# A change to a kernel

A Trainium2 kernel in Tile for eight cores. Each change is traced through the code before it is run; then its result is given, and at the end why.

## The inputs

From the reference program:

~~~python
kernel_name = 'mk_metaformer_d1_conv_nchw256_r4_f57372'
_drawn_inputs = setup_float32
def setup_float32(seed: int=0):
    np.random.seed(seed)
    _w = jnp.asarray
    def _rec_inputs():
        import jax
        import jax.numpy as jnp
        _gk = jax.random.key(0)
        x = -7.109e-05 + 0.9999 * jax.random.normal(jax.random.fold_in(_gk, 1), (16, 64, 32, 32), jnp.float32)
        return x
    x = _rec_inputs()
    def _L0_conv_setup():
        import jax, jax.numpy as jnp
        import numpy as np
        B, C, H, W_ = (16, 64, 32, 32)
        key = jax.random.key(0)
        k1, k2 = jax.random.split(key)
        x = jax.random.normal(k1, (B, C, H, W_), dtype=jnp.float32)
        Wm = jax.random.normal(k2, (C, C), dtype=jnp.float32) * (1.0 / np.sqrt(C))
        b = jnp.zeros((C,), dtype=jnp.float32)
        return {'x': x, 'W': Wm, 'b': b}
    _L0_conv_all = _L0_conv_setup()
    _L0_conv_in = {k: v for k, v in _L0_conv_all.items() if k in ('W', 'b')}
    del _L0_conv_all
    def _L0_ffn_setup():
        import math
        import jax, jax.numpy as jnp
        import numpy as np
        CAPACITY_FACTOR = 1.25
        key = jax.random.key(0)
        ks = jax.random.split(key, 5)
        B, L, D, F, E = (8, 2048, 64, 256, 8)
        h = jax.random.normal(ks[0], (B, L, D), dtype=jnp.float32)
        gate_w = jax.random.normal(ks[1], (D, E), dtype=jnp.float32) * 0.02
        gate_b = jnp.zeros((E,), dtype=jnp.float32)
        w1 = jax.random.normal(ks[2], (E, D, F), dtype=jnp.float32) * (1.0 / math.sqrt(D))
        b1 = jnp.zeros((E, F), dtype=jnp.float32)
        w2 = jax.random.normal(ks[3], (E, F, D), dtype=jnp.float32) * (1.0 / math.sqrt(F))
        b2 = jnp.zeros((E, D), dtype=jnp.float32)
        return {'h': h, 'gate_w': gate_w, 'gate_b': gate_b, 'w1': w1, 'b1': b1, 'w2': w2, 'b2': b2}
    _L0_ffn_all = _L0_ffn_setup()
    _L0_ffn_in = {k: v for k, v in _L0_ffn_all.items() if k in ('gate_w', 'gate_b', 'w1', 'b1', 'w2', 'b2')}
    del _L0_ffn_all
    return {'x': x, 'L0_conv_W': _L0_conv_in['W'], 'L0_conv_b': _L0_conv_in['b'], 'L0_ffn_gate_w': _L0_ffn_in['gate_w'], 'L0_ffn_gate_b': _L0_ffn_in['gate_b'], 'L0_ffn_w1': _L0_ffn_in['w1'], 'L0_ffn_b1': _L0_ffn_in['b1'], 'L0_ffn_w2': _L0_ffn_in['w2'], 'L0_ffn_b2': _L0_ffn_in['b2']}
def setup_float32(seed=0):
    import zlib
    import numpy as np
    out = dict(_drawn_inputs(seed))
    spreads = {'L0_conv_b': (0.0, 0.529),
     'L0_ffn_gate_b': (0.0, 0.1),
     'L0_ffn_b1': (0.0, 0.8),
     'L0_ffn_b2': (0.0, 0.8)}
    factors = {}
    for name, (base, spread) in spreads.items():
        noise = np.random.default_rng([zlib.crc32(name.encode()), seed]).standard_normal(out[name].shape)
        drawn = base * np.exp(spread * noise) if base else spread * noise
        out[name] = jnp.asarray(drawn.astype(out[name].dtype))
    for name, factor in factors.items():
        out[name] = (out[name] * factor).astype(out[name].dtype)
    return out
def setup_inputs():
    return {k: jnp.asarray(v).astype(jnp.bfloat16) for k, v in setup_float32(0).items()}
~~~

## The kernel

This version passes the check below.

~~~python
import numpy as np
import ml_dtypes
from concourse import mybir, bass
from concourse.libnrt import (
    PhysicalAddress,
    get_dma_mask_from_physical,
    logical_to_physical_core_id,
)
CAP = 2560.0
def input_shard_spec():
    return {"x": (("core_a", "core_b", "hbm"), None, None, None)}
def _consts():
    I64 = np.eye(64)
    J64 = np.ones((64, 64))
    C = I64 - J64 / 64.0
    Z = np.zeros((64, 64))
    cm = np.block([[C, Z], [Z, C]])
    dup0 = np.block([[C, C], [Z, Z]])
    dup1 = np.block([[Z, Z], [C, C]])
    blk = np.block([[J64, Z], [Z, J64]]) / 64.0
    ident = np.eye(128)
    p = np.arange(128)
    tri = (p[:, None] < p[None, :]).astype(np.float64)
    e = p % 8
    s = (p // 8 % 2) * 8 + p // 16
    trs = ((s[:, None] < s[None, :]) & (e[:, None] == e[None, :])).astype(np.float64)
    etot = (e[:, None] == np.arange(8)[None, :]).astype(np.float64)
    blk2 = np.zeros((128, 2))
    blk2[:64, 0] = 1 / 64.0
    blk2[64:, 1] = 1 / 64.0
    bm16 = np.zeros((128, 16))
    bm16[:64, :8] = 1
    bm16[64:, 8:] = 1
    sums = np.block([[Z, I64, Z], [Z, I64, Z]])
    sel = np.zeros((16, 2, 4, 128))
    for b in range(2):
        for j in range(4):
            for l in range(2):
                sel[b * 8 + 2 * j + l, b, j, l * 64:(l + 1) * 64] = 1.0
    sel = sel.reshape(16, 1024)
    ramp = np.tile(np.arange(8, 0, -1)[None, :], (128, 1))
    ones = np.ones((128, 1))
    dI = np.concatenate([I64, I64], axis=0)
    a = np.concatenate([cm, dI, blk2, bm16, blk, ident, ramp, ones, dup0, dup1], axis=1)
    b = np.concatenate([tri, trs, etot, sums], axis=1)
    bf = ml_dtypes.bfloat16
    return a.astype(bf), b.astype(bf), sel.astype(bf)
def kernel(tc, ins, outs):
    nc = tc.nc
    bf = mybir.dt.bfloat16
    f32 = mybir.dt.float32
    ALU = mybir.AluOpType
    ACT = mybir.ActivationFunctionType
    AX = mybir.AxisListType
    V, S, G, T = nc.vector, nc.scalar, nc.gpsimd, nc.tensor
    ca_np, cb_np, sel_np = _consts()
    ca_d = nc.inline_tensor(ca_np, name="ca")
    cb_d = nc.inline_tensor(cb_np, name="cb")
    sel_d = nc.inline_tensor(sel_np, name="sel")
    lt = np.zeros((8, 64), np.float32)
    for r in range(8):
        lt[r, : 8 * r] = 1.0
    lt_d = nc.inline_tensor(lt, name="lt")
    with (
        tc.sbuf_pool(name="sbuf", bufs=1) as sb,
        tc.psum_pool(name="ps", bufs=1) as pp,
        tc.tile_pool(name="dr", bufs=1, space=bass.MemoryType.DRAM) as dr,
    ):
        def tl(name, shape, dt=bf):
            return sb.tile(shape, dt, name=name)
        cnt = [0]
        def bank(b, shape, dt=f32):
            cnt[0] += 1
            return pp.tile(shape, dt, name=f"b{b}_{cnt[0]}", offset=b * 2048)
        ENG = mybir.EngineType
        with tc.manual_schedule(engines={ENG.PE, ENG.Activation, ENG.DVE, ENG.Pool, ENG.SP}):
            _body(tc, ins, outs, tl, bank, pp, dr, ca_d, cb_d, sel_d, lt_d, ca_np.shape[1], cb_np.shape[1])
def _body(tc, ins, outs, tl, bank, pp, dr, ca_d, cb_d, sel_d, lt_d, NA, NB):
    nc = tc.nc
    bf = mybir.dt.bfloat16
    f32 = mybir.dt.float32
    ALU = mybir.AluOpType
    ACT = mybir.ActivationFunctionType
    AX = mybir.AxisListType
    V, S, G, T = nc.vector, nc.scalar, nc.gpsimd, nc.tensor
    HS = (0, 1)
    def mm(out, lhsT, rhs, start=True, stop=True):
        T.matmul(out, lhsT, rhs, start=start, stop=stop)
    def tt(out, in0, in1, op):
        V.tensor_tensor(out=out, in0=in0, in1=in1, op=op)
    xsrc = ins["x"][:, :, :, :].rearrange("b c h w -> (b c) (h w)")
    x = [tl(f"x{h}", [128, 512]) for h in HS]
    NC = 210
    ca = tl("ca_sb", [128, NA - NC])
    cmt = tl("cmt", [128, NC])
    cb = tl("cb_sb", [128, NB])
    wg = tl("wg", [64, 73])
    gbb = tl("gbb", [128, 8])
    b1r = tl("b1r", [8, 256])
    sel = tl("sel_sb", [16, 1024])
    b2p = tl("b2p", [128, 128])
    oti = [tl(f"oti{h}", [128, 512]) for h in HS]
    w1 = tl("w1", [128, 4, 256])
    w2 = tl("w2", [128, 2, 8, 64])
    ltm = tl("ltm", [1, 64], f32)
    land = [tl(f"land{q}", [128, 8, 256]) for q in range(5)]
    W, gw = ins["L0_conv_W"], ins["L0_ffn_gate_w"]
    cbv = ins["L0_conv_b"][:].rearrange("(c o) -> c o", o=1)
    b1, b2 = ins["L0_ffn_b1"], ins["L0_ffn_b2"]
    nc.sync.dma_start(out=cmt[:], in_=ca_d[:, 0:NC])
    nc.scalar.dma_start(out=x[0][:], in_=xsrc[:, 0:512])
    S.preload_act_table_set("natural_log_exp_and_others")
    nc.gpsimd.dma_start(out=wg[:, 64:65], in_=cbv)
    nc.sync.dma_start(out=wg[:, 0:64], in_=W[:, :])
    nc.gpsimd.dma_start(out=wg[:, 65:73], in_=gw[:, :])
    nc.sync.dma_start(out=x[1][:], in_=xsrc[:, 512:1024])
    nc.gpsimd.dma_start(out=gbb[:], in_=ins["L0_ffn_gate_b"][:].rearrange("(o e) -> o e", o=1).broadcast_to([128, 8]))
    nc.sync.dma_start(out=ca[:], in_=ca_d[:, NC:NA])
    G.memset(oti[0][:], 0.0)
    G.memset(b2p[:], 0.0)
    G.memset(oti[1][:], 0.0)
    nc.sync.dma_start(out=w1[:], in_=ins["L0_ffn_w1"][:, :, :].rearrange("(j l) c f -> (l c) j f", l=2))
    nc.sync.dma_start(out=b1r[:], in_=b1[:, :])
    nc.sync.dma_start(out=sel[:], in_=sel_d[:, :])
    nc.sync.dma_start(out=cb[:], in_=cb_d[:, :])
    for k in range(2):
        nc.sync.dma_start(out=w2[:, k], in_=ins["L0_ffn_w2"][:, k * 128:(k + 1) * 128, :].rearrange("e f d -> f e d"))
    for b in range(2):
        nc.sync.dma_start(out=b2p[16 + 8 * b:24 + 8 * b, 64 * b:64 * b + 64], in_=b2[:, :])
    pid = nc.sync.partition_id()
    nc.sync.dma_start(out=ltm[:], in_=lt_d[bass.ds(pid, 1), :])
    otd = [dr.tile([2, 2, 8, 256], bf, name=f"otd{h}") for h in HS]
    def cutter(t):
        o = [0]
        def cut(n):
            a = t[:, o[0]:o[0] + n]
            o[0] += n
            return a
        return cut
    cut = cutter(cmt)
    cm, dI, blk2, bm16 = [cut(n) for n in (128, 64, 2, 16)]
    cut = cutter(ca)
    blk, ident, ramp, ones1, dup = [cut(n) for n in (128, 128, 8, 1, 256)]
    cut = cutter(cb)
    tri, trs, etot, sums = [cut(n) for n in (128, 128, 8, 192)]
    wt = tl("wt", [128, 256])
    V.memset(wt[:], 0.0)
    e6 = tl("e6", [128, 1], f32)
    V.memset(e6[:], 1e-6)
    e5 = tl("e5", [128, 1], f32)
    V.memset(e5[:], 1e-5)
    onesf = tl("onesf", [1, 128], f32)
    V.memset(onesf[:], 1.0)
    cmf = tl("cmf", [128, 128], f32)
    PH = [slice(64 * b, 64 * b + 64) for b in range(2)]
    XC = [bank(h, [128, 512]) for h in HS]
    sq = [tl(f"sq{h}", [128, 512]) for h in HS]
    wbs = {}
    def warm(bk, n, c=128):
        if bk not in wbs:
            wbs[bk] = bank(bk, [128, 256])
        for _ in range(n):
            mm(wbs[bk][:, 0:c], wt[:, 0:128], wt[:, 0:c])
    warm(3, 11, 256)
    warm(3, 1, 200)
    xr = bank(5, [128, 64])
    dW = bank(6, [128, 64])
    nbp = bank(4, [128, 1])
    gwp = bank(7, [128, 8])
    for b in range(2):
        mm(xr[PH[b]], x[0][PH[b], 0:1].broadcast_to([64, 64]), cm[PH[b], PH[b]])
    for b in range(2):
        mm(dW[PH[b]], dI[0:64], wg[:, 0:64])
    for b in range(2):
        mm(nbp[PH[b]], dI[0:64], wg[:, 64:65])
    for b in range(2):
        mm(gwp[PH[b]], cm[0:64, 0:64], wg[:, 65:73])
    for h in HS:
        mm(XC[h][:], cm, x[h][:])
    Ws = tl("Ws", [128, 64], f32)
    V.tensor_copy(out=Ws[:], in_=dW[:])
    zj = tl("zj", [128, 2, 64], f32)
    gs = tl("gs", [128, 8], f32)
    vz, zn, rs0, eg, g, lz, nb, eg1 = [gs[:, k:k + 1] for k in range(8)]
    S.activation(zj[:, 0], xr[:], ACT.Square, scale=0.125, accum_out=vz)
    S.activation(lz, vz, ACT.Ln, bias=e6[:])
    S.activation(rs0, lz, ACT.Exp, scale=-0.5)
    V.tensor_scalar(out=nb, in0=nbp[:], scalar1=-1.0, scalar2=None, op0=ALU.mult)
    V.scalar_tensor_tensor(out=zj[:, 1], in0=xr[:], scalar=-1.0, in1=Ws[:], op0=ALU.mult, op1=ALU.mult, accum_out=zn)
    S.activation(eg, zn, ACT.Exp, scale=rs0, bias=nb)
    for h in HS:
        S.activation(sq[h][:], XC[h][:], ACT.Square)
    gwc = tl("gwc", [128, 18], f32)
    gwh = tl("gwh", [128, 2, 16])
    gbf = tl("gbf", [128, 8], f32)
    V.tensor_copy(out=gwc[:, 16:18], in_=blk2)
    b2e = lambda a: a.rearrange("p (b e) -> p b e", b=2)
    tt(b2e(gwc[:, 0:16]), gwp[:].unsqueeze(1).broadcast_to([128, 2, 8]), b2e(bm16), ALU.mult)
    V.tensor_copy(out=cmf[:], in_=cm)
    V.tensor_copy(out=gwh[:, 0], in_=gwc[:, 0:16])
    tt(gwh[:, 1], gwc[:, 0:16], gwh[:, 0], ALU.subtract)
    V.tensor_scalar(out=eg1, in0=eg, scalar1=1.0, scalar2=None, op0=ALU.add)
    V.reciprocal(out=g, in_=eg1)
    GQ = tl("GQ", [128, 18], f32)
    V.tensor_scalar(out=GQ[:], in0=gwc[:], scalar1=g, scalar2=None, op0=ALU.mult)
    rsq = tl("rsq", [128, 4])
    V.tensor_scalar(out=rsq[:, 0:2], in0=GQ[:, 16:18], scalar1=2.0, scalar2=None, op0=ALU.mult)
    V.tensor_scalar(out=rsq[:, 2:4], in0=GQ[:, 16:18], scalar1=g, scalar2=None, op0=ALU.mult)
    G.tensor_scalar(out=b1r[:], in0=b1r[:], scalar1=1 / 64.0, scalar2=None, op0=ALU.mult)
    gdup = tl("gdup", [128, 256])
    V.tensor_scalar(out=gdup[:], in0=dup, scalar1=g, scalar2=None, op0=ALU.mult)
    V.tensor_copy(out=gbf[:], in_=gbb[:])
    xtile = lambda t: x[t // 4][:, (t % 4) * 128:(t % 4 + 1) * 128]
    stile = lambda t: sq[t // 4][:, (t % 4) * 128:(t % 4 + 1) * 128]
    warm(3, 4)
    TE = bank(4, [128, 8, 18])
    for t in range(8):
        mm(TE[:, t, 0:16], xtile(t), gwh[:, 0], True, False)
        mm(TE[:, t, 0:16], xtile(t), gwh[:, 1], False, True)
    for t in range(4):
        mm(TE[:, t, 16:18], stile(t), blk2)
    qp = bank(5, [128, 18])
    mm(qp[:], cmf[:], GQ[:])
    for t in range(4, 8):
        mm(TE[:, t, 16:18], stile(t), blk2)
    VB = [bank(2 + h, [128, 512]) for h in HS]
    mm(VB[0][:], blk, sq[0][:])
    gqh = tl("gqh", [128, 2, 18])
    V.tensor_copy(out=gqh[:, 0], in_=qp[:])
    tt(gqh[:, 1], qp[:], gqh[:, 0], ALU.subtract)
    TL = bank(6, [128, 8, 22])
    for t in range(8):
        mm(TL[:, t, 18:22], stile(t), rsq[:])
    warm(3, 4)
    for t in range(8):
        mm(TL[:, t, 0:18], xtile(t), gqh[:, 0], True, False)
        mm(TL[:, t, 0:18], xtile(t), gqh[:, 1], False, True)
    mm(VB[1][:], blk, sq[1][:])
    sm = lambda n, dt=f32: tl(n, [128, 8, 2], dt)
    lv, cc1, ss1, lv2, r2 = [sm(n) for n in ("lv", "cc1", "ss1", "lv2", "r2")]
    sq2 = sm("sq2", bf)
    RR = tl("RR", [128, 8, 3, 2], f32)
    W6 = tl("W6", [128, 8, 3, 2], f32)
    hm2 = lambda n, dt=f32: [tl(f"{n}{h}", [128, 4, 2], dt) for h in HS]
    mx, pr, gm = hm2("mx"), hm2("pr"), hm2("gm", bf)
    s8 = lambda n, dt=f32: [tl(f"{n}{h}", [128, 4, 2, 8], dt) for h in HS]
    L, E_ = s8("L"), s8("E")
    Gm = s8("Gm", bf)
    OO = [tl(f"OO{h}", [128, 4, 32]) for h in HS]
    OH = tl("OH", [128, 8, 16])
    bc = lambda a: a.unsqueeze(3).broadcast_to([128, 4, 2, 8])
    f16 = lambda a: a.rearrange("p t b e -> p (t b) e")
    f2 = lambda a: a.rearrange("p t k b -> p t (k b)")
    ts = lambda h: slice(4 * h, 4 * h + 4)
    lnv = [tl(f"lnv{h}", [128, 512], f32) for h in HS]
    Rb = [tl(f"Rb{h}", [128, 512]) for h in HS]
    t1 = [tl(f"t1{h}", [128, 512]) for h in HS]
    S.activation(lv[:], TE[:, :, 16:18], ACT.Ln, bias=e6[:])
    S.activation(RR[:, :, 0:2], lv[:].unsqueeze(2).broadcast_to([128, 8, 2, 2]), ACT.Exp, scale=-0.5)
    S.activation(RR[:, :, 2], lv[:], ACT.Exp, scale=-1.0)
    S.activation(lnv[0][:], VB[0][:], ACT.Ln, bias=e6[:])
    S.activation(Rb[0][:], lnv[0][:], ACT.Exp, scale=-0.5)
    tt(f2(W6[:]), TL[:, :, 16:22], f2(RR[:]), ALU.mult)
    for h in HS:
        tt(L[h][:], TL[:, ts(h), 0:16].rearrange("p t (b e) -> p t b e", b=2), bc(RR[:, ts(h), 0]), ALU.mult)
        if h == 0:
            tt(cc1[:], W6[:, :, 0], W6[:, :, 0], ALU.mult)
            tt(ss1[:], W6[:, :, 1], W6[:, :, 2], ALU.add)
    tt(cc1[:], TE[:, :, 16:18], cc1[:], ALU.subtract)
    tt(L[0][:], TE[:, ts(0), 0:16].rearrange("p t (b e) -> p t b e", b=2), L[0][:], ALU.add)
    tt(ss1[:], ss1[:], cc1[:], ALU.add)
    tt(L[1][:], TE[:, ts(1), 0:16].rearrange("p t (b e) -> p t b e", b=2), L[1][:], ALU.add)
    S.activation(lv2[:], ss1[:], ACT.Ln, bias=e5[:])
    S.activation(r2[:], lv2[:], ACT.Exp, scale=-0.5)
    S.activation(sq2[:], lv2[:], ACT.Exp, scale=0.5)
    S.activation(lnv[1][:], VB[1][:], ACT.Ln, bias=e6[:])
    S.activation(Rb[1][:], lnv[1][:], ACT.Exp, scale=-0.5)
    tt(t1[0][:], XC[0][:], Rb[0][:], ALU.mult)
    wc = tl("wc", [128, 4, 256])
    def mkw(k, bk):
        wp = bank(bk, [128, 2, 256])
        mm(wp[:].rearrange("p j f -> p (j f)"), cm, w1[:, 2 * k:2 * k + 2].rearrange("p j f -> p (j f)"), True, False)
        for j in range(2):
            mm(wp[:, j], sel[0:8, (2 * k + j) * 128:(2 * k + j + 1) * 128], b1r[:], False, j == 1)
        S.activation(wc[:, 2 * k:2 * k + 2], wp[:], ACT.Copy)
    hdt = [tl(f"hd{h}", [128, 2, 2, 256]) for h in HS]
    hd = [hdt[q // 2][:, q % 2].rearrange("p b t -> p (b t)") for q in range(4)]
    qs = lambda q: slice((q % 2) * 256, (q % 2) * 256 + 256)
    HB = (7, 2, 0, 6)
    hp = [bank(HB[k], [128, 512]) for k in range(4)]
    def hdx(h, bs=(0, 1)):
        for b in bs:
            mm(hp[2 * h + b][:], dup[:, b * 128:(b + 1) * 128], x[h][:], True, False)
    def hds(h, b):
        for t in range(4):
            mm(hp[2 * h + b][:, t * 128:(t + 1) * 128], sq2[:, 4 * h + t, b:b + 1].broadcast_to([128, 128]), ident, False, False)
    def hdg(h, b):
        mm(hp[2 * h + b][:], gdup[:, b * 128:(b + 1) * 128], t1[h][:], False, True)
    def hde(h, bs=(0, 1)):
        for b in bs:
            S.activation(hdt[h][:, :, b], hp[2 * h + b][:].rearrange("p (q t) -> p q t", q=2), ACT.Copy)
    mkw(0, 5)
    hdx(0)
    mkw(1, 6)
    for b in range(2):
        hds(0, b)
        hdg(0, b)
    hde(0)
    hdx(1, (0,))
    hds(1, 0)
    ov = lambda h, k: OO[h][:, :, 16 * k:16 * k + 16].rearrange("p t (b e) -> p t b e", b=2)
    for h in HS:
        tt(L[h][:], L[h][:], bc(r2[:, ts(h)]), ALU.mult)
    for h in HS:
        tt(f16(L[h][:]), f16(L[h][:]), gbf[:].unsqueeze(1).broadcast_to([128, 8, 8]), ALU.add)
    for h in HS:
        V.tensor_reduce(out=mx[h][:], in_=L[h][:], axis=AX.X, op=ALU.max)
    for h in HS:
        tt(L[h][:], L[h][:], bc(mx[h][:]), ALU.subtract)
    for h in HS:
        V.scalar_tensor_tensor(out=f16(Gm[h][:]), in0=f16(L[h][:]), scalar=0.0, in1=ramp.unsqueeze(1).broadcast_to([128, 8, 8]), op0=ALU.is_ge, op1=ALU.mult)
    for h in HS:
        V.tensor_reduce(out=gm[h][:], in_=Gm[h][:], axis=AX.X, op=ALU.max)
    for h in HS:
        tt(ov(h, 0), Gm[h][:], bc(gm[h][:]), ALU.is_equal)
    M = [tl(f"M{q}", [128, 2, 4, 256]) for q in range(4)]
    xm = [tl(f"xm{i}", [128, 4, 512]) for i in range(2)]
    pb = bank(3, [128, 1024], bf)
    pot = pb[:, 0:512]
    pc = pb[:, 512:544].bitcast(f32)
    csp, tp = pc[:, 0:1], pc[:, 8:16]
    def tr(h, n, tiles=(0, 1, 2, 3)):
        for t in tiles:
            T.transpose(pot[0:n, t * 128:(t + 1) * 128], OO[h][:, t, 0:n], ident)
    def mkot(h):
        for q in range(2):
            if h or q:
                nc.sync.dma_start(
                    out=otd[h][q].rearrange("l r t -> r l t"),
                    in_=oti[h][0:16, q * 256:(q + 1) * 256])
        for q in (2 * h, 2 * h + 1):
            if q:
                for l in range(2):
                    nc.sync.dma_start(
                        out=M[q][64 * l:64 * l + 64].rearrange("c b j t -> c (b j t)"),
                        in_=otd[h][q % 2, l].rearrange("r t -> (r t)").unsqueeze(0).broadcast_to([64, 2048]))
    tr(0, 16)
    hdx(1, (1,))
    hds(1, 1)
    G.tensor_tensor(out=ov(0, 1), in0=ov(0, 0), in1=bc(sq2[:, ts(0)]), op=ALU.mult)
    tt(t1[1][:, 0:256], XC[1][:, 0:256], Rb[1][:, 0:256], ALU.mult)
    V.tensor_copy(out=oti[0][0:16, 0:256], in_=pot[0:16, 0:256])
    tt(t1[1][:, 256:512], XC[1][:, 256:512], Rb[1][:, 256:512], ALU.mult)
    V.tensor_copy(out=oti[0][0:16, 256:512], in_=pot[0:16, 256:512])
    mkot(0)
    for h in HS:
        S.activation(E_[h][:], L[h][:], ACT.Exp)
    for h in HS:
        V.tensor_copy(out=OH[:, ts(h)], in_=OO[h][:, :, 0:16])
    OHf = OH[:].rearrange("p t k -> p (t k)")
    csb = tl("csb", [128, 1])
    csB = csb[:].broadcast_to([128, 128])
    PMB = (5, 1, 4, 2)
    pm = [bank(PMB[j], [128, 2, 256]) for j in range(4)]
    for j in range(4):
        for b in range(2):
            mm(pm[j][:, b], sel[:, (b * 4 + j) * 128:(b * 4 + j + 1) * 128], oti[0][0:16, 0:256])
    mm(csp, OHf, ones1)
    fl = lambda a: a[:].rearrange("p a b -> p (a b)")
    pay = tl("pay", [1, 8], f32)
    z0 = bank(7, [128, 512])
    def z0mm(j):
        mm(z0[:], wc[:, j, 0:128], xm[0][:, j], j == 0, j == 3)
    M0c = lambda j: S.activation(M[0][:, :, j], pm[j][:], ACT.Copy)
    xm0 = lambda j: tt(xm[0][:, j].rearrange("p (b t) -> p b t", b=2), M[0][:, :, j], hdt[0][:, 0], ALU.mult)
    tt(xm[0][:, 0], fl(pm[0]), hd[0], ALU.mult)
    V.tensor_copy(out=csb[:], in_=csp)
    z0mm(0)
    mm(tp, csB, etot)
    hdg(1, 0)
    M0c(1)
    xm0(1)
    V.tensor_copy(out=pay[:], in_=tp[0:1, :])
    z0mm(1)
    hdg(1, 1)
    M0c(2)
    xm0(2)
    z0mm(2)
    tr(1, 16)
    M0c(3)
    xm0(3)
    z0mm(3)
    M0c(0)
    hde(1, (0,))
    V.tensor_copy(out=oti[1][0:16, :], in_=pot[0:16, :])
    mkot(1)
    for h in HS:
        V.tensor_reduce(out=pr[h][:], in_=E_[h][:], axis=AX.X, op=ALU.add)
    for h in HS:
        V.reciprocal(out=pr[h][:], in_=pr[h][:])
    for h in HS:
        tt(pr[h][:], pr[h][:], r2[:, ts(h)], ALU.mult)
    hm = [[tl(f"hm{i}{f}", [128, 512]) for f in range(2)] for i in range(2)]
    ym = [[tl(f"ym{i}{b}", [128, 4, 256]) for b in range(2)] for i in range(2)]
    ys = [[tl(f"ys{i}{b}", [128, 2, 256]) for b in range(2)] for i in range(2)]
    yb = [tl(f"yb{b}", [128, 4, 256]) for b in range(2)]
    tmp = [tl(f"tmp{i}", [128, 256], f32) for i in range(2)]
    outq = [tl(f"outq{q}", [128, 256]) for q in range(5)]
    pkc = tl("pkc", [128, 512])
    x1 = [tl(f"x1{h}", [128, 512], f32) for h in HS]
    def ffn_x(q):
        for k in range(2):
            ks = slice(2 * k, 2 * k + 2)
            tt(xm[q % 2][:, ks].rearrange("p j (b t) -> p b j t", b=2), M[q][:, :, ks], hdt[q // 2][:, q % 2].unsqueeze(2).broadcast_to([128, 2, 2, 256]), ALU.mult)
    def ffn_a(q):
        i = q % 2
        for f in range(2):
            z = bank(f, [128, 512]) if q or f else z0
            for j in range(4 if q or f else 0):
                mm(z[:], wc[:, j, f * 128:(f + 1) * 128], xm[i][:, j], j == 0, j == 3)
            S.activation(hm[i][f][:], z[:], ACT.Relu)
            if q == 0 and f == 0:
                hde(1, (1,))
    Y = {}
    def ffn_b(q, b):
        ffn_y(q, b)
        ffn_m(q, b)
    ORD = ((0, 0), (0, 2), (1, 0), (0, 1), (1, 1), (1, 2), (0, 3), (1, 3))
    def ffn_y(q, b, part=ORD):
        i = q % 2
        bs = slice(b * 256, (b + 1) * 256)
        bk = 2 + 2 * (b if q else 1 - b)
        if (q, b) not in Y:
            Y[q, b] = [bank(bk + k, [128, 2, 256]) for k in range(2)]
        y = Y[q, b]
        for k, j in part:
            mm(y[j // 2][:, j % 2], w2[:, k, 2 * j:2 * j + 2, :].rearrange("p e d -> p (e d)"), hm[i][k][:, bs], k == 0, k == 1)
    def ffn_m(q, b, ks=(0, 1), direct=False, mid=()):
        i = q % 2
        y, m = Y[q, b], ym[i][b]
        for k in ks:
            k2 = slice(2 * k, 2 * k + 2)
            src = y[k][:]
            if not direct:
                src = yb[b][:, k2]
                S.activation(src, y[k][:], ACT.Copy)
            tt(m[:, k2], src, M[q][:, b, k2], ALU.mult)
            if mid:
                mid.pop(0)()
        if q < 3:
            tt(ys[i][b][:], m[:, 0:2], m[:, 2:4], ALU.add)
            if mid:
                mid.pop(0)()
            tt(ys[i][b][:, 0], ys[i][b][:, 0], ys[i][b][:, 1], ALU.add)
    def ffn_c(q):
        i = q % 2
        py = bank(7, [128, 256])
        mm(py[:], b2p[:], oti[q // 2][:, qs(q)], True, False)
        for b in range(2):
            mm(py[:], sums[:, 64 - 64 * b:192 - 64 * b], ys[i][b][:, 0], False, b == 1)
        if q < 2:
            tt(tmp[i][:], py[:], pkc[:, qs(q)], ALU.mult)
            G.tensor_tensor(out=outq[q][:], in0=tmp[i][:], in1=x1[0][:, qs(q)], op=ALU.add)
        else:
            tt(outq[q][:], py[:], x1[1][:, qs(q)], ALU.add)
    def ffn_last():
        q, i = 3, 1
        py = [bank(7 - b, [128, 256]) for b in range(2)]
        def part(b, js):
            for j in js:
                mm(py[b][:], sums[:, 64 - 64 * b:192 - 64 * b], ym[i][b][:, j], False, j == 1)
        def fin(b):
            ps = slice(64 * b, 64 * b + 64)
            tt(outq[q + b][ps], py[b][ps], x1[1][ps, qs(q)], ALU.add)
        for b in range(2):
            mm(py[b][:], b2p[:], oti[1][:, qs(q)], True, False)
        ffn_m(q, 0, (1,), True)
        part(0, (2, 3))
        ffn_m(q, 0, (0,))
        part(0, (0, 1))
        ffn_m(q, 1, (1,), True)
        part(1, (2, 3))
        ffn_m(q, 1, (0,))
        part(1, (0, 1))
        fin(0)
        fin(1)
    ffn_a(0)
    every = tl("every", [1, 8, 8], f32)
    with tc.collective(replica_groups=[list(range(8))], shared_outs=[every[:], *[l[:] for l in land]], sems=7) as cc:
        cc.remote_dma_broadcast_einops(every[:], pay[:], remote_sem=cc.sems[0], repeat="R p f -> S p R f")
        cc.wait_inc(cc.sems[0], 16, acquire=[every[:]])
        for h in HS:
            xg = tl(f"xg{h}", [128, 512])
            V.tensor_scalar(out=xg[:], in0=t1[h][:], scalar1=g, scalar2=None, op0=ALU.mult)
            G.tensor_tensor(out=x1[h][:], in0=xg[:], in1=x[h][:], op=ALU.add)
        masked = tl("masked", [1, 8, 8], f32)
        base = tl("base", [1, 8], f32)
        tt(masked[:], every[:], ltm[:].rearrange("p (r e) -> p r e", r=8), ALU.mult)
        V.tensor_reduce(out=base[:], in_=masked[:].rearrange("p r e -> p e r"), axis=AX.X, op=ALU.add)
        ffn_x(1)
        for p in (ORD[:2], ORD[2:]):
            for b in range(2):
                ffn_y(0, b, p)
        rkp = bank(7, [128, 16, 8])
        rkf = rkp[:].rearrange("p s e -> p (s e)")
        mm(rkf, tri, OHf, True, False)
        mm(rkf, csB, trs, False, False)
        mm(rkp[:], onesf[:], base[:].unsqueeze(1).broadcast_to([1, 16, 8]), False, True)
        p3 = bank(6, [128, 1024], bf)
        for t in range(4):
            T.transpose(p3[0:32, t * 128:(t + 1) * 128], OO[0][:, t, 0:32], ident)
        rk = tl("rk", [128, 16, 8], f32)
        pos = tl("pos", [128, 16], f32)
        pk = [tl(f"pk{h}", [128, 4, 2]) for h in HS]
        ffn_m(0, 0, mid=[
            lambda: tt(rk[:], rkp[:], OHf.rearrange("p (s e) -> p s e", e=8), ALU.mult),
            lambda: V.tensor_reduce(out=pos[:], in_=rk[:], axis=AX.X, op=ALU.add)])
        for h in (1, 0):
            V.scalar_tensor_tensor(out=pk[h][:], in0=pos[:].rearrange("p (t b) -> p t b", b=2)[:, ts(h)], scalar=CAP, in1=pr[h][:], op0=ALU.is_lt, op1=ALU.mult)
        pkx = tl("pkx", [128, 4, 2, 64])
        G.tensor_copy(out=pkx[:], in_=pk[0][:].unsqueeze(3).broadcast_to([128, 4, 2, 64]))
        ffn_m(0, 1)
        S.activation(oti[0][0:32, :], p3[0:32, 0:512], ACT.Copy)
        sp = tl("sp", [128, 4, 2])
        G.tensor_tensor(out=sp[:], in0=pk[1][:], in1=sq2[:, ts(1)], op=ALU.mult)
        G.tensor_tensor(out=ov(1, 1), in0=ov(1, 0), in1=bc(sp[:]), op=ALU.mult)
        def mkpk():
            pkp = bank(6, [128, 512])
            for t in range(4):
                mm(pkp[:, t * 128:(t + 1) * 128], pkx[:, t].rearrange("p b d -> p (b d)"), ident)
            S.activation(pkc[:], pkp[:], ACT.Copy)
        def pkhd(q):
            pd = bank(0, [128, 2, 256])
            for b in range(2):
                for t in range(2):
                    mm(pd[:, b, t * 128:(t + 1) * 128], pk[1][:, 2 * (q % 2) + t, b:b + 1].broadcast_to([128, 128]), ident)
            tt(hdt[1][:, q % 2], pd[:], hdt[1][:, q % 2], ALU.mult)
        def oti1():
            p2 = bank(6, [128, 1024], bf)
            for t in range(4):
                T.transpose(p2[0:32, t * 128:(t + 1) * 128], OO[1][:, t, 0:32], ident)
            S.activation(oti[1][0:32, :], p2[0:32, 0:512], ACT.Copy)
        od = outs[0][:, :, :, :].rearrange("(r b) c h w -> (b c) r (h w)", b=2)
        def ship(*parts):
            ets = [mybir.EngineType.Pool, mybir.EngineType.SP] + [mybir.EngineType.Activation] * (len(parts) > 1)
            for arm in tc.SwitchCoreId(ets, n=128):
                rank = arm.logical % 8
                phys = lambda rr: logical_to_physical_core_id(arm.logical - rank + rr, arm.node_id_4, trn_type="TRN2")
                root = phys(0)
                mask = lambda rr: get_dma_mask_from_physical(phys(rr), root)
                if rank:
                    pa = PhysicalAddress.from_phys(root, node_id=arm.node_id_4)
                    n = bin(mask(rank)).count("1")
                    for k, o in enumerate(parts):
                        ps = PS[o]
                        cc.remote_dma(land[o][ps, rank], outq[o][ps], remote_sem=cc.sems[1 + o], pid=pa.pnc, routing_id=pa.rid, dma_engine_mask=mask(rank), local_sem=cc.sems[6])
                    cc.wait_inc(cc.sems[6], n * len(parts), acquire_for_writing=[outq[o][PS[o]] for o in parts], block_collective=True)
                else:
                    tot = sum(bin(mask(rr)).count("1") for rr in range(1, 8))
                    cc.wait_entry_barrier(synchronizes=[land[o][:] for o in parts])
                    engs = (nc.sync, nc.scalar)
                    for k, o in enumerate(parts):
                        ps, cs = PS[o], CS[o]
                        engs[k].dma_start(out=od[ps, 0, cs], in_=outq[o][ps])
                    for k, o in enumerate(parts):
                        ps, cs = PS[o], CS[o]
                        cc.wait_inc(cc.sems[1 + o], tot, acquire=[land[o][ps]])
                        engs[k].dma_start(out=od[ps, 1:8, cs], in_=land[o][ps, 1:8])
        PS = [slice(0, 128)] * 3 + [slice(0, 64), slice(64, 128)]
        CS = [slice(256 * o, 256 * o + 256) for o in (0, 1, 2, 3, 3)]
        ffn_a(1)
        pkhd(2)
        ffn_x(2)
        ffn_y(1, 0)
        mkpk()
        ffn_c(0)
        ship(0)
        ffn_m(1, 0)
        ffn_y(1, 1)
        oti1()
        ffn_m(1, 1)
        ffn_a(2)
        pkhd(3)
        ffn_c(1)
        ship(1)
        ffn_x(3)
        ffn_b(2, 0)
        ffn_b(2, 1)
        ffn_a(3)
        ffn_c(2)
        ship(2)
        ffn_y(3, 0)
        ffn_y(3, 1)
        ffn_last()
        ship(3, 4)
~~~

## The check

Each version is built for the chip and then run in the instruction-level simulator with its race detector on. The run must end, and the outputs must be finite and agree with the reference within bounds. A version can fail by a data race, a semaphore race, a deadlock, NaN or inf, wrong values, a read of memory that it has not written, or a refusal by the build. The simulator fills memory that was never written with NaN and refuses most reads of bytes that still belong to an earlier tile. Tile gives a tile its slot at its first write; tiles of one tag take their slots in the order in which the code first writes them, while other ready work may be reordered; a deadlock over slots is found when the kernel is built.

## Change 1, to the kernel above

~~~diff
--- before.py
+++ after.py
@@ -96,8 +96,8 @@
     cb = tl("cb_sb", [128, NB])
     wg = tl("wg", [64, 73])
     gbb = tl("gbb", [128, 8])
-    b1r = tl("b1r", [8, 256])
-    sel = tl("sel_sb", [16, 1024])
+    b1r = tl("b1r", [128, 256])
+    sel = tl("sel_sb", [128, 1024])
     b2p = tl("b2p", [128, 128])
     oti = [tl(f"oti{h}", [128, 512]) for h in HS]
     w1 = tl("w1", [128, 4, 256])
@@ -107,6 +107,8 @@
     W, gw = ins["L0_conv_W"], ins["L0_ffn_gate_w"]
     cbv = ins["L0_conv_b"][:].rearrange("(c o) -> c o", o=1)
     b1, b2 = ins["L0_ffn_b1"], ins["L0_ffn_b2"]
+    G.memset(sel[:], 0.0)
+    G.memset(b1r[:], 0.0)
     nc.sync.dma_start(out=cmt[:], in_=ca_d[:, 0:NC])
     nc.scalar.dma_start(out=x[0][:], in_=xsrc[:, 0:512])
     S.preload_act_table_set("natural_log_exp_and_others")
@@ -120,8 +122,8 @@
     G.memset(b2p[:], 0.0)
     G.memset(oti[1][:], 0.0)
     nc.sync.dma_start(out=w1[:], in_=ins["L0_ffn_w1"][:, :, :].rearrange("(j l) c f -> (l c) j f", l=2))
-    nc.sync.dma_start(out=b1r[:], in_=b1[:, :])
-    nc.sync.dma_start(out=sel[:], in_=sel_d[:, :])
+    nc.sync.dma_start(out=b1r[0:8], in_=b1[:, :])
+    nc.sync.dma_start(out=sel[0:16], in_=sel_d[:, :])
     nc.sync.dma_start(out=cb[:], in_=cb_d[:, :])
     for k in range(2):
         nc.sync.dma_start(out=w2[:, k], in_=ins["L0_ffn_w2"][:, k * 128:(k + 1) * 128, :].rearrange("e f d -> f e d"))
@@ -246,7 +248,9 @@
     s8 = lambda n, dt=f32: [tl(f"{n}{h}", [128, 4, 2, 8], dt) for h in HS]
     L, E_ = s8("L"), s8("E")
     Gm = s8("Gm", bf)
-    OO = [tl(f"OO{h}", [128, 4, 32]) for h in HS]
+    OO = [tl(f"OO{h}", [128, 4, 128]) for h in HS]
+    for h in HS:
+        G.memset(OO[h][:], 0.0)
     OH = tl("OH", [128, 8, 16])
     bc = lambda a: a.unsqueeze(3).broadcast_to([128, 4, 2, 8])
     f16 = lambda a: a.rearrange("p t b e -> p (t b) e")
@@ -281,7 +285,7 @@
         wp = bank(bk, [128, 2, 256])
         mm(wp[:].rearrange("p j f -> p (j f)"), cm, w1[:, 2 * k:2 * k + 2].rearrange("p j f -> p (j f)"), True, False)
         for j in range(2):
-            mm(wp[:, j], sel[0:8, (2 * k + j) * 128:(2 * k + j + 1) * 128], b1r[:], False, j == 1)
+            mm(wp[:, j], sel[:, (2 * k + j) * 128:(2 * k + j + 1) * 128], b1r[:], False, j == 1)
         S.activation(wc[:, 2 * k:2 * k + 2], wp[:], ACT.Copy)
     hdt = [tl(f"hd{h}", [128, 2, 2, 256]) for h in HS]
     hd = [hdt[q // 2][:, q % 2].rearrange("p b t -> p (b t)") for q in range(4)]
@@ -325,13 +329,11 @@
         tt(ov(h, 0), Gm[h][:], bc(gm[h][:]), ALU.is_equal)
     M = [tl(f"M{q}", [128, 2, 4, 256]) for q in range(4)]
     xm = [tl(f"xm{i}", [128, 4, 512]) for i in range(2)]
-    pb = bank(3, [128, 1024], bf)
-    pot = pb[:, 0:512]
-    pc = pb[:, 512:544].bitcast(f32)
-    csp, tp = pc[:, 0:1], pc[:, 8:16]
-    def tr(h, n, tiles=(0, 1, 2, 3)):
-        for t in tiles:
-            T.transpose(pot[0:n, t * 128:(t + 1) * 128], OO[h][:, t, 0:n], ident)
+    def tr(h, bk):
+        pot = bank(bk, [128, 512])
+        for t in range(4):
+            mm(pot[:, t * 128:(t + 1) * 128], OO[h][:, t], ident)
+        return pot
     def mkot(h):
         for q in range(2):
             if h or q:
@@ -344,14 +346,14 @@
                     nc.sync.dma_start(
                         out=M[q][64 * l:64 * l + 64].rearrange("c b j t -> c (b j t)"),
                         in_=otd[h][q % 2, l].rearrange("r t -> (r t)").unsqueeze(0).broadcast_to([64, 2048]))
-    tr(0, 16)
+    pot0 = tr(0, 3)
     hdx(1, (1,))
     hds(1, 1)
     G.tensor_tensor(out=ov(0, 1), in0=ov(0, 0), in1=bc(sq2[:, ts(0)]), op=ALU.mult)
     tt(t1[1][:, 0:256], XC[1][:, 0:256], Rb[1][:, 0:256], ALU.mult)
-    V.tensor_copy(out=oti[0][0:16, 0:256], in_=pot[0:16, 0:256])
+    V.tensor_copy(out=oti[0][0:16, 0:256], in_=pot0[0:16, 0:256])
     tt(t1[1][:, 256:512], XC[1][:, 256:512], Rb[1][:, 256:512], ALU.mult)
-    V.tensor_copy(out=oti[0][0:16, 256:512], in_=pot[0:16, 256:512])
+    V.tensor_copy(out=oti[0][0:16, 256:512], in_=pot0[0:16, 256:512])
     mkot(0)
     for h in HS:
         S.activation(E_[h][:], L[h][:], ACT.Exp)
@@ -364,7 +366,9 @@
     pm = [bank(PMB[j], [128, 2, 256]) for j in range(4)]
     for j in range(4):
         for b in range(2):
-            mm(pm[j][:, b], sel[:, (b * 4 + j) * 128:(b * 4 + j + 1) * 128], oti[0][0:16, 0:256])
+            mm(pm[j][:, b], sel[:, (b * 4 + j) * 128:(b * 4 + j + 1) * 128], oti[0][:, 0:256])
+    pc = bank(3, [128, 16])
+    csp, tp = pc[:, 0:1], pc[:, 8:16]
     mm(csp, OHf, ones1)
     fl = lambda a: a[:].rearrange("p a b -> p (a b)")
     pay = tl("pay", [1, 8], f32)
@@ -386,14 +390,11 @@
     M0c(2)
     xm0(2)
     z0mm(2)
-    tr(1, 16)
     M0c(3)
     xm0(3)
     z0mm(3)
     M0c(0)
     hde(1, (0,))
-    V.tensor_copy(out=oti[1][0:16, :], in_=pot[0:16, :])
-    mkot(1)
     for h in HS:
         V.tensor_reduce(out=pr[h][:], in_=E_[h][:], axis=AX.X, op=ALU.add)
     for h in HS:
@@ -451,13 +452,20 @@
             tt(ys[i][b][:], m[:, 0:2], m[:, 2:4], ALU.add)
             if mid:
                 mid.pop(0)()
-            tt(ys[i][b][:, 0], ys[i][b][:, 0], ys[i][b][:, 1], ALU.add)
+            if b == 0 or q == 0:
+                tt(ys[i][b][:, 0], ys[i][b][:, 0], ys[i][b][:, 1], ALU.add)
+    PY = {}
+    def ffn_c1(q):
+        i = q % 2
+        PY[q] = py = bank(7, [128, 256])
+        mm(py[:], b2p[:], oti[q // 2][:, qs(q)], True, False)
+        mm(py[:], sums[:, 64:192], ys[i][0][:, 0], False, False)
     def ffn_c(q):
         i = q % 2
-        py = bank(7, [128, 256])
-        mm(py[:], b2p[:], oti[q // 2][:, qs(q)], True, False)
-        for b in range(2):
-            mm(py[:], sums[:, 64 - 64 * b:192 - 64 * b], ys[i][b][:, 0], False, b == 1)
+        py = PY[q]
+        n = 1 if q == 0 else 2
+        for k in range(n):
+            mm(py[:], sums[:, 0:128], ys[i][1][:, k], False, k == n - 1)
         if q < 2:
             tt(tmp[i][:], py[:], pkc[:, qs(q)], ALU.mult)
             G.tensor_tensor(out=outq[q][:], in0=tmp[i][:], in1=x1[0][:, qs(q)], op=ALU.add)
@@ -498,17 +506,21 @@
         tt(masked[:], every[:], ltm[:].rearrange("p (r e) -> p r e", r=8), ALU.mult)
         V.tensor_reduce(out=base[:], in_=masked[:].rearrange("p r e -> p e r"), axis=AX.X, op=ALU.add)
         ffn_x(1)
-        for p in (ORD[:2], ORD[2:]):
-            for b in range(2):
-                ffn_y(0, b, p)
+        for b in range(2):
+            ffn_y(0, b, ORD[:2])
+        pot1 = tr(1, 6)
+        for b in range(2):
+            ffn_y(0, b, ORD[2:])
+        V.tensor_copy(out=oti[1][0:16, :], in_=pot1[0:16, :])
+        mkot(1)
         rkp = bank(7, [128, 16, 8])
         rkf = rkp[:].rearrange("p s e -> p (s e)")
         mm(rkf, tri, OHf, True, False)
         mm(rkf, csB, trs, False, False)
         mm(rkp[:], onesf[:], base[:].unsqueeze(1).broadcast_to([1, 16, 8]), False, True)
-        p3 = bank(6, [128, 1024], bf)
+        p3 = bank(6, [128, 512])
         for t in range(4):
-            T.transpose(p3[0:32, t * 128:(t + 1) * 128], OO[0][:, t, 0:32], ident)
+            mm(p3[:, t * 128:(t + 1) * 128], OO[0][:, t], ident)
         rk = tl("rk", [128, 16, 8], f32)
         pos = tl("pos", [128, 16], f32)
         pk = [tl(f"pk{h}", [128, 4, 2]) for h in HS]
@@ -520,7 +532,7 @@
         pkx = tl("pkx", [128, 4, 2, 64])
         G.tensor_copy(out=pkx[:], in_=pk[0][:].unsqueeze(3).broadcast_to([128, 4, 2, 64]))
         ffn_m(0, 1)
-        S.activation(oti[0][0:32, :], p3[0:32, 0:512], ACT.Copy)
+        S.activation(oti[0][0:32, :], p3[0:32, :], ACT.Copy)
         sp = tl("sp", [128, 4, 2])
         G.tensor_tensor(out=sp[:], in0=pk[1][:], in1=sq2[:, ts(1)], op=ALU.mult)
         G.tensor_tensor(out=ov(1, 1), in0=ov(1, 0), in1=bc(sp[:]), op=ALU.mult)
@@ -536,10 +548,10 @@
                     mm(pd[:, b, t * 128:(t + 1) * 128], pk[1][:, 2 * (q % 2) + t, b:b + 1].broadcast_to([128, 128]), ident)
             tt(hdt[1][:, q % 2], pd[:], hdt[1][:, q % 2], ALU.mult)
         def oti1():
-            p2 = bank(6, [128, 1024], bf)
+            p2 = bank(6, [128, 512])
             for t in range(4):
-                T.transpose(p2[0:32, t * 128:(t + 1) * 128], OO[1][:, t, 0:32], ident)
-            S.activation(oti[1][0:32, :], p2[0:32, 0:512], ACT.Copy)
+                mm(p2[:, t * 128:(t + 1) * 128], OO[1][:, t], ident)
+            S.activation(oti[1][0:32, :], p2[0:32, :], ACT.Copy)
         od = outs[0][:, :, :, :].rearrange("(r b) c h w -> (b c) r (h w)", b=2)
         def ship(*parts):
             ets = [mybir.EngineType.Pool, mybir.EngineType.SP] + [mybir.EngineType.Activation] * (len(parts) > 1)
@@ -571,25 +583,31 @@
         ffn_a(1)
         pkhd(2)
         ffn_x(2)
+        mkpk()
         ffn_y(1, 0)
-        mkpk()
+        ffn_c1(0)
         ffn_c(0)
         ship(0)
         ffn_m(1, 0)
         ffn_y(1, 1)
-        oti1()
         ffn_m(1, 1)
         ffn_a(2)
         pkhd(3)
+        ffn_c1(1)
+        ffn_y(2, 0, ORD[:2])
         ffn_c(1)
         ship(1)
         ffn_x(3)
-        ffn_b(2, 0)
+        ffn_y(2, 0, ORD[2:])
+        ffn_m(2, 0)
         ffn_b(2, 1)
+        oti1()
         ffn_a(3)
+        ffn_c1(2)
+        ffn_y(3, 0, ORD[:2])
         ffn_c(2)
         ship(2)
-        ffn_y(3, 0)
+        ffn_y(3, 0, ORD[2:])
         ffn_y(3, 1)
         ffn_last()
         ship(3, 4)
~~~

### Trace

1. The hunks in order.
- `b1r` and `sel` become 128 partitions tall, with `G.memset` to zero first and the DMAs landing in `b1r[0:8]` and `sel[0:16]`.
- `OO` becomes `[128, 4, 128]` with a memset.
- `mkw` contracts over all 128 partitions.
- `tr(h, bk)` becomes four matmuls against `ident` into its own fp32 bank tile. `pot0` takes bank 3 and `pot1` bank 6, and `pc` becomes a separate bank 3 tile.
- `pm` reads `oti[0][:, 0:256]`.
- The half-1 transpose and `mkot(1)` move into the collective.
- `ffn_m` skips the last add for b=1, q>0. `ffn_c` splits into `ffn_c1` and `ffn_c` through `PY`.
- `p3` and `p2` become fp32.
- The tail is reordered: `mkpk` goes earlier, `oti1` later, and `ffn_y` is split by `ORD`.

2. Does the taller `sel`/`b1r` product keep its value? `sel[:, ...]` has nonzero rows 0..15 and zeros in 16..127. For `mkw`, `b1r` rows 8..127 are zero, so rows 8..15 of `sel` meet zeros. The Pool scale `G.tensor_scalar(out=b1r[:], ...)` reads 128 rows, all written by memset or DMA. Both DMAs come after the memsets in code, and the overlap of the same tile is a tracked write-after-write. For `pm`, `oti[0]` rows 16..127 come from `G.memset(oti[0][:], 0.0)`, and rows 0..15 from the two copies out of `pot0`. No byte is unwritten.

3. Is `OO` fully defined at each transpose? The memset fills 128 columns per tile, then `ov(h, 0)` writes 0..15 and `ov(h, 1)` writes 16..31. `tr(0, 3)` runs before `ov(0,1)` is written, so columns 16..127 are zero; the later Pool write is a tracked write-after-read. `p3` comes after `ov(0,1)`, and `oti1` after `ov(1,1)`. With lhsT `OO[h][:, t]` and rhs `ident`, the output is the transpose, 128 × 128. The bf16 values times 1.0 plus zeros are exact in fp32. Four such blocks make 512 fp32, exactly 2 KiB, one bank. Each block has its own start and stop; the Trainium skill says a later start clears bits, not data, so the earlier blocks survive.

4. Bank 3 by owner, up to `Y[0,1][1]`: the warm tile, `VB[1]`, `pot0`, `pc`, `Y[0,1][1]`. `VB[1]` is last read by `S.activation(lnv[1][:], VB[1][:], ...)`, before `tr(0, 3)`. `pot0` is last read by the second `V.tensor_copy` into `oti[0]`, before `mm(csp, OHf, ones1)`. `csp` is read into `csb`, and `tp`, produced from `csb`, into `pay`. Both reads stand before `ffn_y(0, 1, ORD[:2])`, whose (0,2) entry first touches bank 3. Starting `tp` clears the bits of `csp`, but `csp` accumulates nothing further. No owner is accessed after its successor's first write.

5. Bank 6 by owner: after `hp[3]` come `pot1`, `p3`, `pkp`, `p2` and `ffn_last`'s `py[1]`. `hp[3]` is read by `hde(1, (1,))` inside `ffn_a(0)`, before `tr(1, 6)`. `pot1` is read by `V.tensor_copy(out=oti[1][0:16, :], ...)`, which precedes `p3`. `p3` is evacuated to `oti[0]` before `mkpk` runs, `pkp` to `pkc`, and `p2` by the ACT copy before `ffn_a(3)`. Each retirement precedes the next owner in code.

6. Could the moved transpose create a cycle? The VectorE queue holds `masked`, `base`, `ffn_x(1)`, then the `pot1` copy. The PE queue holds `ORD[:2]` for both b, `tr(1, 6)`, `ORD[2:]`, the `rkp` matmuls (needing `base`), then `p3` (needing the `pot1` copy). The copy needs only `tr(1, 6)`, which does not need `base`. `mkot(1)` waits on the copy and sits on the SP queue ahead of every `ship`, so no remote wait holds it back. `M[2]` is first read in `ffn_x(2)` and `M[3]` in `ffn_x(3)`, both later in code. All edges run forward.

7. Are the bytes of `oti[1]` right at each use? `mkot(1)` reads rows 0..15 into `otd[1]`. `oti1` later rewrites rows 0..31 after `ffn_b(2, 1)`, a tracked write-after-read against that DMA. The first consumers of rows 16..31 are `ffn_c1(2)` and `ffn_last`, both after `oti1()`. `ffn_c1(0)` and `ffn_c1(1)` use `oti[0]`, ready since the `p3` copy.

8. The split sum.
- q=0: `ffn_m` folds both b, and `n = 1` reads `ys[0][1][:, 0]`, the whole sum.
- q=1 and q=2: b=1 stays as two columns, `n = 2`, and both are added in PSUM.
- b=0 is always folded, and `ffn_c1` reads column 0 with `sums[:, 64:192]`. b=1 uses `sums[:, 0:128]`, the slice that the old formula gives.
- q=3 does not enter the branch.
The start is on the `b2p` matmul alone, and the stop on k = n-1. The `mid` list has two entries, both popped in the k loop, so the later `if mid` is false.

9. Does another matmul disturb the open group in bank 7? Between `ffn_c1(1)` and `ffn_c(1)` stands `ffn_y(2, 0, ORD[:2])`, in banks 2 and 3. Between `ffn_c1(2)` and `ffn_c(2)` stands `ffn_y(3, 0, ORD[:2])`, again banks 2 and 3. Neither start reaches bank 7. From `z0` on its owners run `z0` (Relu in `ffn_a(0)`), `rkp` (read through `mid`), `PY[0]`, `PY[1]`, `PY[2]`, then `py[0]`; each `PY` is read in its `ffn_c` before the next `ffn_c1`.

10. The split `ffn_y`. The `ORD[:2]` entries (0,0) and (0,2) start columns 0 of the two tiles. (1,0) then closes column 0 before (0,1) opens column 1 in that bank; (1,2) closes before (0,3). No two groups are open in one bank. For q=2, banks 2 and 3 last held `Y[1,0]`, read in `ffn_m(1, 0)`. For q=3 they held `Y[2,0]`, read in `ffn_m(2, 0)`. `hm[0][0]` for q=2 comes from `ffn_a(2)`, and `hm[1][0]` for q=3 from `ffn_a(3)`, both earlier. `Y[q, b]` is kept, so the second part reuses the tile.

11. Buffer reuse and space. `ys[0][0]` is rewritten in `ffn_m(2, 0)`, after `ffn_c1(0)` read it; `ys[0][1]` after `ffn_c(0)`. `mkpk` needs `pkx`, written earlier on Pool, and `ffn_c(0)` reads `pkc` after it. `OO` grows by 2 × 768 = 1536 bytes per partition; `sel` and `b1r` keep their per-partition size. No old `pot` or `pb` name is used after the removal, and no GpSimd instruction touches PSUM.

12. Weighing. No fault was found. The riskiest new access is `tr(1, 6)` in bank 6 among its successive owners, closed by `V.tensor_copy(out=oti[1][0:16, :], in_=pot1[0:16, :])` standing before `p3`. How the collective treats ordinary DMAs such as those of `mkot(1)` is not printed, though `ship` issues ordinary DMAs inside it too. The forecast is a pass.

Verdict before the run: it passes the check (chance of passing: 88 in 100).

### Result

The version passed the check.

## Why change 1 passed

A near version deadlocked:

~~~text
concourse.bass_interp.DeadlockException: Deadlock detected!
Tile b3_31_517 (needed by I-518, InstMatmult from kernel.py::88) is waiting for a slot of tag 'offset=6144 bytes=2048 bufs=1 align_bytes=32' of pool 'ps' (bufs=1); all of that tag's slots are held by b3_30_514.
If the tiles on a line above must be live at the same time, raise bufs= for their tag or give some of them another tag.
If tiles on the same bytes must be live at the same time, give one of them other bytes, for example with offset= or a larger ring window.
Core 0, ins I-519, InstMatmult from kernel.py::88 deadlocked waiting for instruction I-518, InstMatmult from kernel.py::88 to start in instruction I-519
[cut]
~~~

From that version to this one:

~~~diff
--- before.py
+++ after.py
@@ -330,6 +330,6 @@
     M = [tl(f"M{q}", [128, 2, 4, 256]) for q in range(4)]
     xm = [tl(f"xm{i}", [128, 4, 512]) for i in range(2)]
-    def tr(h):
-        pot = bank(3, [128, 512])
+    def tr(h, bk):
+        pot = bank(bk, [128, 512])
         for t in range(4):
             mm(pot[:, t * 128:(t + 1) * 128], OO[h][:, t], ident)
@@ -347,5 +347,5 @@
                         out=M[q][64 * l:64 * l + 64].rearrange("c b j t -> c (b j t)"),
                         in_=otd[h][q % 2, l].rearrange("r t -> (r t)").unsqueeze(0).broadcast_to([64, 2048]))
-    pot0 = tr(0)
+    pot0 = tr(0, 3)
     hdx(1, (1,))
     hds(1, 1)
@@ -509,5 +509,5 @@
         for b in range(2):
             ffn_y(0, b, ORD[:2])
-        pot1 = tr(1)
+        pot1 = tr(1, 6)
         for b in range(2):
             ffn_y(0, b, ORD[2:])
~~~

The easiest place to break is `pot1`, written between the two halves of `ffn_y(0, b, ...)`. After `ORD[:2]`, `Y[0, 0]` holds banks 4 and 5 and `Y[0, 1]` banks 2 and 3, all with matmuls in `ORD[2:]` still to come.

The near version put `pot1` in bank 3. Offset 6144 is 3 × 2048. Counting the `bank` calls in the printed code, call 30 is the second tile of `Y[0, 1]` and call 31 is `pot1`, which are the `b3_30_514` and `b3_31_517` of the message. `pot1` needs the slot that `Y[0, 1]` frees only after its `ORD[2:]` matmuls and its reads in `ffn_m(0, 1)`. Under the manual schedule those matmuls stand behind `tr(1)` on TensorE, so neither can start.

`pot1 = tr(1, 6)` prevents this. The last owner of bank 6, `hp[3]`, was read by `hde(1, (1,))` in `ffn_a(0)`, so the slot frees without any later PE instruction. The next owner, `p3`, needs only the VectorE copy of `pot1`.

The rule is that a slot goes to a tile at its first write and returns after the previous tile's last access. Its first half comes from the check's description; the message shows the slot still held by the earlier tile. The near version yields no program, so nothing of it reaches a chip. This version on hardware: not run.

The trace in hindsight. The forecast was right. Step 5 decided it, giving bank 6's owners and the read that retires `hp[3]`; step 10 had the split halves but did not name bank 3 as held across them.

Step 6 is false where it says "so no remote wait holds it back". The `pot1` copy stands on VectorE after `tt(masked[:], every[:], ...)`, whose read of `every` waits for 16 counts on `cc.sems[0]`, so `mkot(1)` does wait on the remote arrivals. This makes no cycle: `pay` is copied from `tp` before that, and its broadcast needs nothing from `pot1`.

The pass settles the doubt about ordinary DMAs of `mkot(1)` inside the collective in the simulator. No step rested on left-out lines.

To carry over. When a matmul into a fresh PSUM tile is inserted between two halves of a split accumulation, list the banks the first half leaves held and check that the new tile's bank is none of them, and that its last owner is fully read by earlier instructions.
